# A change to a kernel

A Trainium2 kernel in raw Bass. Each change is traced through the code before it is run; then its result is given, and at the end why.

## The inputs

From the reference program:

~~~python
kernel_name = 'mk_flamingo_gated_d1_seqx_r4_1268f4'
~~~

The reference program's inputs, by name, type and shape:

~~~text
x: float32 [32, 112, 256]
ctx_1024: float32 [32, 375, 256]
g_xattn: float32 [1]
g_ffn: float32 [1]
L0_xattn_ln_m_g: float32 [256]
L0_xattn_ln_m_b: float32 [256]
L0_xattn_ln_l_g: float32 [256]
L0_xattn_ln_l_b: float32 [256]
L0_xattn_Wq: float32 [256, 1024]
L0_xattn_Wkv: float32 [256, 2048]
L0_xattn_Wout: float32 [1024, 256]
L0_ffn_gate_w: float32 [256, 8]
L0_ffn_w1: float32 [8, 256, 1024]
L0_ffn_b1: float32 [8, 1024]
L0_ffn_w2: float32 [8, 1024, 256]
L0_ffn_b2: float32 [8, 256]
~~~

## The kernel

This version passes the check below. Parts that the changes do not touch are left out, as marked.

~~~python
import concourse.bass as bass
from concourse import mybir
from contextlib import ExitStack
F32 = mybir.dt.float32
F32R = mybir.dt.float32r
F16 = mybir.dt.float16
I32 = mybir.dt.int32
U32 = mybir.dt.uint32
ALU = mybir.AluOpType
ACT = mybir.ActivationFunctionType
AX = mybir.AxisListType
NB, LQ, LC, D = 32, 112, 375, 256
H, DH = 16, 64
LK = LC + LQ
LKP = LK + LK % 2
KD = D // 128
CT, CP = 3, LC // 3
NP = H // 2
KT = 4
INNER = H * DH
E, TOPK, F = 8, 2, 1024
EPS = 1e-5
ROWS = 256
TILES = (NB * LQ * TOPK + E * (ROWS - 1)) // ROWS
X_SCALE = 1024.0
P_SHIFT = 14 * 0.6931471805599453
V_SCALE = 2.0 ** -23
PS = 4
# ... lines 29 to 35 stand in the diff
def is_batch(b):
    return 0 <= b < NB
def units_of(t):
    b, j = span(t)
# ... lines 40 to 49 stand in the diff
def attention(nc, x, ctx_in, g_x, ln_m_g, ln_m_b, ln_l_g, ln_l_b, wq, wkv, wout, gate_w, x2_out, xn_out, top_v, top_i, ident, w1, w2, peaks):
    with ExitStack() as st:
        sb = lambda name, shape, dt=F32: st.enter_context(nc.sbuf_tensor(name, shape, dt))
        sem = lambda name: st.enter_context(nc.semaphore(name))
        bank = lambda name: st.enter_context(nc.psum_tensor(name, [128, 512], F32))
        wkv_hi = sb("wkv_hi", [128, KD, 2 * INNER], F16)
        wkv_lo = sb("wkv_lo", [128, KD, 2 * INNER], F16)
        wq_hi = sb("wq_hi", [128, KD, INNER], F16)
        wq_lo = sb("wq_lo", [128, KD, INNER], F16)
        wout_hi = sb("wout_hi", [128, NP, D], F16)
        wout_lo = sb("wout_lo", [128, NP, D], F16)
        gate_sb = sb("gate_sb", [128, KD, E])
        affine = sb("affine", [128, 4, KD])
# ... lines 63 to 69 left out
        scale_i = sb("att_scale_i", [128, 2, 4], I32)
        scale = scale_i[:, 0].bitcast(F32)
        inverse = scale_i[:, 1].bitcast(F32)
        undo = sb("att_undo", [128, 6])
        ctx_sb = sb("ctx_sb", [128, 2, CT, D])
        x_sb = sb("x_sb", [128, 2, D])
# ... lines 76 to 82 stand in the diff
        kv_hi = sb("kv_hi", [128, 2, KD, LKP], F16)
        kv_lo = sb("kv_lo", [128, 2, KD, LKP], F16)
        q_hi = sb("q_hi", [128, NP, LQ], F32R)
        q_lo = sb("q_lo", [128, NP, LQ], F32R)
        k_hi = sb("k_hi", [128, NP, LKP], F32R)
        k_lo = sb("k_lo", [128, NP, LKP], F32R)
        v_sb = sb("v_sb", [128, 2, KT, H, 2, DH], F16)
        p_f = sb("p_f", [128, 2, 2, 512])
        p_parts = sb("p_parts", [128, PS, 2, 2, 512], F16)
        pt_sb = sb("pt_sb", [128, PS, 16 * LQ + 16], F16)
        neg_max = sb("neg_max", [128, 2, 4])
        shift = sb("shift", [128, 2, 4])
        row_sum = sb("row_sum", [128, 4, 4])
        inv_sum = sb("inv_sum", [128, 4, 4])
        o_sum = sb("o_sum", [128, 2, 4, DH])
        o_f = sb("o_f", [128, 2, 4, DH])
        o_parts = sb("o_parts", [128, 2, 2, INNER], F16)
        ot_sb = sb("ot_sb", [128, 2, 16 * LQ + 16], F16)
        res_sb = sb("res_sb", [128, 2, D])
        x2_sb = sb("x2_sb", [128, 2, D])
        xn_sb = sb("xn_sb", [128, 2, D])
# ... lines 104 to 106 left out
        xnt_sb = sb("xnt_sb", [128, KD, LQ])
# ... lines 108 to 110 left out
        w_part = sb("w_part", [128, 2, 512])
        scores_ps = [bank(f"scores_ps{n}") for n in range(4)]
        proj_ps = [bank("proj_ps0"), bank("proj_ps1")]
        pv_ps = bank("pv_ps")
        tail_ps = bank("tail_ps")
        w_loaded = sem("w_loaded"); wq_loaded = sem("wq_loaded"); wout_loaded = sem("wout_loaded"); small_loaded = sem("small_loaded")
        part_loaded = sem("part_loaded"); peak_done = sem("peak_done"); set_up = sem("set_up"); tanh_done = sem("tanh_done")
        scale_step = sem("scale_step"); peaks_moved = sem("att_peaks_moved"); scales_ready = sem("att_scales_ready")
        w_high = sem("att_w_high"); w_ready = sem("w_ready"); v_cleared = sem("v_cleared")
        ctx_loaded = [sem("ctx_loaded0"), sem("ctx_loaded1")]
        res_loaded = [sem("res_loaded0"), sem("res_loaded1")]
        stats_done = sem("stats_done"); moments_done = sem("moments_done"); pool_step = sem("pool_step")
        norm_done = sem("norm_done")
        proj_done = sem("proj_done")
        kq_high = sem("kq_high"); kq_low = sem("kq_low"); v_high = sem("v_high"); v_low = sem("v_low")
        kv_affine = sem("kv_affine"); kvhi_done = sem("kvhi_done"); kvlo_done = sem("kvlo_done")
        scores_done = sem("scores_done"); max_done = sem("max_done"); bias_done = sem("bias_done"); exp_done = sem("exp_done")
        p_high = sem("p_high"); p_low = sem("p_low"); p_moved = [sem(f"p_moved{n}") for n in range(PS)]
        pv_done = sem("pv_done"); inv_done = sem("inv_done"); o_summed = sem("o_summed"); o_scaled = sem("o_scaled"); o_high = sem("o_high"); o_low = sem("o_low")
        o_moved = [sem("o_moved0"), sem("o_moved1")]
        out_done = sem("out_done"); x2_done = sem("x2_done"); stats2_done = sem("stats2_done"); rstd2_done = sem("rstd2_done")
        xn_done = sem("xn_done"); xnt_done = sem("xnt_done"); xnt_copied = sem("xnt_copied"); logits_done = sem("logits_done")
        logits_copied = sem("logits_copied"); top_done = sem("top_done"); stored = [sem("stored0"), sem("stored1")]
        block = st.enter_context(nc.Block())
        v_flat = v_sb[:, :, :, :, :, :].rearrange("p a b c e d -> p (a b c e d)").bitcast(F32)
        stage = v_flat[:, 0:KD * 2 * INNER].rearrange("p (k n) -> p k n", k=KD)
        stage_q = v_flat[:, KD * 2 * INNER:KD * 3 * INNER].rearrange("p (k n) -> p k n", k=KD)
        stage_out = v_flat[:, KD * 3 * INNER:KD * 3 * INNER + NP * D].rearrange("p (j n) -> p j n", j=NP)
        def unit_ready(kind, index):
            n = UNIT_NUMBER[kind, index]
            return n + 1, proj_ps[n % 2]
# ... lines 142 to 153 stand in the diff
                s = b % 2
                sp.dma_start(ctx_sb[0:CP, s], ctx_in[b].rearrange("(t p) d -> p t d", p=CP)).then_inc(ctx_loaded[s], 16)
                sp.dma_start(x_sb[0:LQ, s], x[b]).then_inc(ctx_loaded[s], 16)
            load(0)
            for k in range(KD):
                sp.dma_start(stage[:, k], wkv[k * 128:(k + 1) * 128]).then_inc(w_loaded, 16)
            for n, a in enumerate((ln_m_g, ln_m_b, ln_l_g, ln_l_b)):
                sp.dma_start(affine[:, n, :], a.rearrange("(k p) -> p k", p=128), allow_slow_non_contiguous=True).then_inc(small_loaded, 16)
            sp.dma_start(tanh_g[:, :], g_x.partition_broadcast(128)).then_inc(small_loaded, 16)
            sp.dma_start(gate_sb[:, :, :], gate_w.rearrange("(k p) e -> p k e", p=128)).then_inc(small_loaded, 16)
            sp.dma_start(stage_q, wq.rearrange("(k p) n -> p k n", p=128)).then_inc(wq_loaded, 16)
            sp.dma_start(stage_out, wout.rearrange("(j p) n -> p j n", p=128)).then_inc(wout_loaded, 16)
            load(1)
            for t in STEPS:
                b, j = span(t)
                for p in (t - 2, t - 1):
                    if t % 2 == 1 or not is_pair(p):
                        continue
                    s = p % PS
                    sp.wait_ge(p_low, 2 * p + 2)
                    if p >= PS:
                        sp.wait_ge(pv_done, p - PS + 1)
                    sp.dma_start_transpose(pt_sb[:, s, 0:16 * LQ].rearrange("p (n q) -> p n q", q=LQ),
                                           p_parts[0:LQ, s].rearrange("p h a n -> p (h a n)")).then_inc(p_moved[s], 16)
                ob = out_batch(t, NP + 5)
                if ob is not None:
                    s = ob % 2
                    sp.wait_ge(o_low, 4 * ob + 4)
                    if ob >= 2:
# ... lines 183 to 191 stand in the diff
                    for n, w in enumerate((w1, w2)):
                        rows = w.rearrange("e a b -> (e a) b")
                        each = rows.shape[0] // NB
# ... lines 195 to 205 stand in the diff
                    sp.dma_start(x2_out[ob], x2_sb[0:LQ, s]).then_inc(stored[s], 16)
                    sp.wait_ge(xn_done, ob + 1)
                    sp.dma_start(xn_out[ob], xn_sb[0:LQ, s]).then_inc(stored[s], 16)
            for s in stored:
                sp.wait_ge(s, NB // 2 * 32)
        @block.gpsimd
        def _(pool):
            pool.memset(ident[:, :], 0.0).then_inc(pool_step, 1)
            pool.memset(half[:, :], -0.5).then_inc(pool_step, 1)
            pool.wait_ge(pool_step, 2)
            pool.affine_select(out=ident[:, :], in_=ident[:, :], compare_op=ALU.not_equal, fill=1.0, base=0,
                               pattern=[[-1, 128]], channel_multiplier=1).then_inc(pool_step, 1)
            pool.memset(kv_f[:, :, LK:LKP], 0.0).then_inc(pool_step, 1)
            pool.memset(ones[:, :], 1.0).then_inc(pool_step, 1)
            pool.memset(moments[:, :, :], 1.0).then_inc(pool_step, 1)
            pool.memset(eps[:, :], EPS).then_inc(pool_step, 1)
            pool.wait_ge(pool_step, 7)
            pool.sem_inc(set_up, 1)
            for s in range(PS):
# ... lines 225 to 246 stand in the diff
                    pool.tensor_tensor(p_parts[0:LQ, p % PS, h, 1, 0:LK], p_f[0:LQ, p % 2, h, 0:LK], p_parts[0:LQ, p % PS, h, 0, 0:LK], ALU.subtract).then_inc(p_low, 1)
            def o_low_of(g):
                b, n = g // 4, g % 4
                pool.wait_ge(o_high, g + 1)
                pool.tensor_tensor(o_parts[0:LQ, b % 2, 1, 4 * DH * n:4 * DH * (n + 1)], o_f[0:LQ, g % 2].rearrange("p h d -> p (h d)"),
                                   o_parts[0:LQ, b % 2, 0, 4 * DH * n:4 * DH * (n + 1)], ALU.subtract).then_inc(o_low, 1)
            for t in STEPS:
                b, j = span(t)
                g = (t - LAG - 2) // 2
                if t % 2 == 0 and is_pair(t - 2):
                    p_low_of(t - 2)
                if t % 2 == 0 and 0 <= g < PAIRS // 2:
                    pool.wait_ge(o_summed, g + 1)
                    pool.wait_ge(inv_done, g + 1)
                    if g >= 2:
                        pool.wait_ge(o_high, g - 1)
# ... lines 263 to 300 stand in the diff
                    pool.wait_ge(rstd2_done, 2 * ob + 1)
                    pool.tensor_tensor(rstd2[0:LQ, 1:2], rstd2[0:LQ, 0:1], half[0:LQ, 0:1], ALU.pow).then_inc(rstd2_done, 1)
        @block.scalar
        def _(act):
            act.wait_ge(small_loaded, 16 * 6)
            act.activation(tanh_g[:, :], tanh_g[:, :], ACT.Tanh).then_inc(tanh_done, 1)
# ... lines 307 to 314 stand in the diff
                    if p >= 2:
                        act.wait_ge(p_low, 2 * (p - 2) + 2)
                n = 2 * (p % 2) + h
                act.activation(p_f[0:LQ, p % 2, h, 0:LK], scores_ps[n][0:LQ, 0:LK], ACT.Exp, bias=shift[0:LQ, p // 2 % 2, n:n + 1],
                               accum_out=row_sum[0:LQ, p // 2 % 4, n:n + 1]).then_inc(exp_done, 1)
            def p_high_of(p):
                if p >= PS:
                    act.wait_ge(p_moved[p % PS], 16 * (p // PS))
                for h in range(2):
                    act.wait_ge(exp_done, 2 * p + h + 1)
                    act.activation(p_parts[0:LQ, p % PS, h, 0, 0:LK], p_f[0:LQ, p % 2, h, 0:LK], ACT.Copy).then_inc(p_high, 1)
# ... lines 326 to 334 stand in the diff
                    act.activation(q_hi[:, 4 * n:4 * n + 4], ps[:, 0:4 * LQ].rearrange("p (m q) -> p m q", m=4), ACT.Copy,
# ... lines 336 to 362 stand in the diff
                    done, ps = unit_ready("V", t + NP)
                    act.wait_ge(proj_done, done)
                    c, half_ = j % KT, j // KT
                    rows = 128 if c < KT - 1 else LKP - 128 * (KT - 1)
                    if b in (-1, 0) and j == 0:
# ... lines 368 to 373 stand in the diff
                    p_high_of(t - 1)
        @block.vector
        def _(dve):
            dve.wait_ge(set_up, 1)
            n_step = [0]
# ... lines 379 to 382 left out
            def weight_scales():
                flat = lambda a: a.rearrange("p k n -> p (k n)")
                dve.wait_ge(small_loaded, 16 * 6)
                dve.tensor_reduce(peak[:, 3:4], affine[:, 0:4:2, :], AX.XY, ALU.max, apply_absolute_value=True)
                dve.tensor_reduce(peak[:, 4:5], affine[:, 1:4:2, :], AX.XY, ALU.max, apply_absolute_value=True)
                dve.wait_ge(w_loaded, 32)
                dve.tensor_reduce(peak[:, 0:1], flat(stage), AX.X, ALU.max, apply_absolute_value=True)
                dve.wait_ge(wq_loaded, 16)
                dve.tensor_reduce(peak[:, 1:2], flat(stage_q), AX.X, ALU.max, apply_absolute_value=True)
                dve.wait_ge(wout_loaded, 16)
                then(dve.tensor_reduce(peak[:, 2:3], flat(stage_out), AX.X, ALU.max, apply_absolute_value=True))
                dve.sem_inc(peaks_moved, 1)
                dve.wait_ge(peaks_moved, 2)
                then(dve.tensor_reduce(peak_t[:, :], tail_ps[0:5, 0:128], AX.X, ALU.max))
# ... lines 397 to 399 left out
                then(dve.tensor_copy(peak_e[:, :], tail_ps[:, 128:133]))
                then(dve.scalar_tensor_tensor(out=peak_e[:, 3:4], in0=peak_e[:, 3:4], scalar=16.0, in1=peak_e[:, 4:5], op0=ALU.mult, op1=ALU.add))
                then(dve.tensor_scalar(exponent[:, 0], peak_e[:, 0:4].bitcast(I32), 23, None, ALU.arith_shift_right))
                then(dve.tensor_scalar(exponent[:, 1], exponent[:, 0], -1.0, 268.0, ALU.mult, ALU.add))
                then(dve.tensor_scalar(exponent[:, 2], exponent[:, 1], 156.0, None, ALU.min))
                then(dve.tensor_scalar(exponent[:, 3], exponent[:, 2], -1.0, 254.0, ALU.mult, ALU.add))
                then(dve.tensor_scalar(scale_i[:, :, :], exponent[:, 2:4], float(2 ** 23), None, ALU.mult))
                dve.sem_inc(scales_ready, 1)
                then(dve.tensor_scalar(affine[:, :, :].rearrange("p a k -> p (a k)"), affine[:, :, :].rearrange("p a k -> p (a k)"), scale[:, 3:4], None, ALU.mult))
                then(dve.tensor_tensor(undo[:, 2:3], inverse[:, 3:4], inverse[:, 0:1], ALU.mult))
                then(dve.tensor_scalar(undo[:, 3:4], undo[:, 2:3], inverse[:, 2:3], 1.0 / V_SCALE, ALU.mult, ALU.mult))
                then(dve.tensor_scalar(undo[:, 4:5], undo[:, 2:3], inverse[:, 3:4], float(DH) ** -0.5, ALU.mult, ALU.mult))
                then(dve.tensor_scalar(undo[:, 0:1], undo[:, 4:5], inverse[:, 1:2], None, ALU.mult))
                dve.wait_ge(tanh_done, 1)
                then(dve.tensor_scalar(undo[:, 1:2], undo[:, 3:4], tanh_g[:, :], None, ALU.mult))
                dve.sem_inc(scales_ready, 1)
            def split_kv_weights():
# ... lines 417 to 431 stand in the diff
                dve.tensor_reduce(neg_max[0:LQ, p // 2 % 2, n:n + 1], scores_ps[n][0:LQ, 0:LK], AX.X, ALU.max, negate=True).then_inc(max_done, 1)
            def bias(p):
                n = 2 * (p % 2)
                dve.wait_ge(max_done, 2 * p + 2)
                dve.tensor_scalar(shift[0:LQ, p // 2 % 2, n:n + 2], neg_max[0:LQ, p // 2 % 2, n:n + 2], P_SHIFT, None, ALU.add).then_inc(bias_done, 1)
# ... lines 437 to 458 stand in the diff
                    dve.scalar_tensor_tensor(out=q_lo[:, 4 * n:4 * n + 4], in0=ps[:, 0:4 * LQ].rearrange("p (m q) -> p m q", m=4), scalar=undo[:, 0:1],
                                             in1=q_hi[:, 4 * n:4 * n + 4].bitcast(F32), op0=ALU.mult, op1=ALU.subtract).then_inc(kq_low, 1)
                if t % 2 == 0 and is_pair(t):
                    maximum(t, 0)
                    maximum(t, 1)
# ... lines 464 to 467 left out
                if is_pair(t + NP):
                    done, ps = unit_ready("K", t + NP)
                    dve.wait_ge(kq_high, kq_count("K", t + NP))
                    dve.tensor_tensor(k_lo[:, j], ps[:, 0:LKP], k_hi[:, j].bitcast(F32), ALU.subtract).then_inc(kq_low, 1)
                    done, ps = unit_ready("V", t + NP)
                    dve.wait_ge(v_high, t + NP + 1)
                    c, half_ = j % KT, j // KT
                    rows = 128 if c < KT - 1 else LKP - 128 * (KT - 1)
# ... lines 476 to 506 stand in the diff
                    dve.wait_ge(res_loaded[s], 16 * (ob // 2 + 1))
                    if ob >= 2:
                        dve.wait_ge(stored[s], 32 * (ob // 2))
                    dve.scalar_tensor_tensor(out=x2_sb[0:LQ, s], in0=tail_ps[0:LQ, 0:D], scalar=undo[0:LQ, 1:2], in1=res_sb[0:LQ, s],
                                             op0=ALU.mult, op1=ALU.add).then_inc(x2_done, 1)
                    dve.wait_ge(x2_done, ob + 1)
# ... lines 513 to 527 stand in the diff
                    dve.max_index(max_i[0:LQ, :], max_v[0:LQ, :], logits_sb[0:LQ, :]).then_inc(top_done, 1)
                    dve.wait_ge(top_done, 2 * ob + 2)
                    dve.tensor_copy(top_v[0:LQ, ob], max_v[0:LQ, 0:TOPK])
                    dve.tensor_copy(top_i[0:LQ, ob], max_i[0:LQ, 0:TOPK])
        @block.tensor
        def _(pe):
            pe.wait_ge(set_up, 1)
            pe.wait_ge(peaks_moved, 1)
            nc.tensor.transpose(tail_ps[0:5, 0:128], peak[:, :], ident[:, :]).then_inc(peaks_moved, 1)
            pe.wait_ge(peaks_moved, 3)
            nc.tensor.matmul(tail_ps[:, 128:133], ones[0:5, :], peak_diag[:, :], start=True, stop=True).then_inc(peaks_moved, 1)
            def take(kind, index):
                n = UNIT_NUMBER[kind, index]
                if n >= 2:
                    old, i = UNITS[n - 2]
                    if old in ("K", "Q"):
# ... lines 544 to 546 left out
                    else:
                        pe.wait_ge(kv_affine, i + 1)
                return proj_ps[n % 2]
            def three(out, lhs, rhs):
                n = 0
                for k in range(KD):
                    for a, c in ((0, 0), (0, 1), (1, 0)):
                        last = nc.tensor.matmul(out, lhs(a, k), rhs(c, k), start=(n == 0), stop=(n == 3 * KD - 1))
                        n += 1
                return last
            for t in STEPS:
                b, j = span(t)
                s1 = (b + 1) % 2
                if t % 2 == 0 and is_pair(t):
# ... lines 561 to 566 left out
                    for p in (t, t + 1):
                        for n, (qq, kk) in enumerate(((q_hi, k_hi), (q_hi, k_lo), (q_lo, k_hi))):
                            for h in range(2):
                                rows = slice(64 * h, 64 * h + 64)
                                last = nc.tensor.matmul(scores_ps[2 * (p % 2) + h][0:LQ, 0:LKP], qq[rows, p % NP], kk[rows, p % NP], start=(n == 0), stop=(n == 2))
                                if n == 2:
                                    last.then_inc(scores_done, 1)
                if is_pair(t + NP):
                    if j == 0:
                        pe.wait_ge(kvlo_done, 2 * (b + 1) + 2)
                        if b == -1:
                            pe.wait_ge(w_ready, 2)
                    ps = take("K", t + NP)
                    three(ps[:, 0:LKP], lambda a, k: (wkv_hi, wkv_lo)[a][:, k, j * 128:j * 128 + 128],
                          lambda c, k: (kv_hi, kv_lo)[c][:, s1, k]).then_inc(proj_done, 1)
                    c_, half_ = j % KT, j // KT
                    rows = 128 if c_ < KT - 1 else LKP - 128 * (KT - 1)
                    ps = take("V", t + NP)
                    three(ps[0:rows, :], lambda a, k: (kv_hi, kv_lo)[a][:, s1, k, c_ * 128:c_ * 128 + rows],
                          lambda c, k: (wkv_hi, wkv_lo)[c][:, k, INNER + half_ * 512:INNER + half_ * 512 + 512]).then_inc(proj_done, 1)
                p = t - LAG
                if is_pair(p):
                    pb, pj = span(p)
                    s, sv = p % PS, pb % 2
                    pe.wait_ge(p_moved[s], 16 * (p // PS + 1))
                    if pj == 0:
                        pe.wait_ge(v_low, NP * (pb + 1))
                    if p % 2 == 0 and p >= 2:
                        pe.wait_ge(o_summed, p // 2)
                    for h in range(2):
                        n = 2 * pj + h
                        at = 128 * (2 * (p % 2) + h)
                        block_of = lambda a, c: pt_sb[:, s, ((2 * h + a) * KT + c) * LQ:((2 * h + a) * KT + c) * LQ + 128]
                        for a, c in ((0, 0), (1, 0), (1, 1), (1, 2), (1, 3), (0, 1), (0, 2), (0, 3)):
                            if a == 0:
                                last = nc.tensor.matmul(pv_ps[:, at:at + 128], block_of(0, c), v_sb[:, sv, c, n].rearrange("p a d -> p (a d)"), start=(c == 0), stop=(c == KT - 1))
# ... lines 603 to 609 stand in the diff
                        pe.wait_ge(w_ready, 4)
                    pe.wait_ge(o_moved[s], 16 * (ob // 2 + 1))
                    if ob >= 1:
                        pe.wait_ge(logits_copied, ob)
                    for i in range(NP):
# ... lines 615 to 642 stand in the diff
                    for m in range(4):
                        i = 4 * n + m
                        last = three(ps[:, m * LQ:(m + 1) * LQ], lambda a, k: (wq_hi, wq_lo)[a][:, k, i * 128:i * 128 + 128],
                                     lambda c, k: (kv_hi, kv_lo)[c][:, s1, k, LC:LK])
                    last.then_inc(proj_done, 1)
def routed_ffn(nc, g_x, w1, b1, w2, b2, x2_in, xn_in, out, y_rows, top_v, top_i, peaks):
    NTOK = NB * TOPK
    with ExitStack() as st:
        sb = lambda name, shape, dt=F32: st.enter_context(nc.sbuf_tensor(name, shape, dt))
        sem = lambda name: st.enter_context(nc.semaphore(name))
        bank = lambda name: st.enter_context(nc.psum_tensor(name, [128, 512], F32))
        KF = F // 128
        w1_hi = sb("w1_hi", [128, KD, E, F], F16)
        w1_lo = sb("w1_lo", [128, KD, E, F], F16)
        w2_hi = sb("w2_hi", [128, KF, E, D], F16)
        w2_lo = sb("w2_lo", [128, KF, E, D], F16)
        space = sb("space", [128, NB + 4, D])
        N_HALF = 2 * TILES
# ... lines 661 to 663 left out
        x_sb = space[:, 0:4].rearrange("p (s a) d -> p s a d", s=2)
# ... lines 665 to 675 left out
        b2_sb = sb("b2_sb", [128, E, D])
# ... lines 677 to 685 left out
        scale = scale_i[:, 0].bitcast(F32)
# ... lines 687 to 723 left out
        step = sem("step"); counted = sem("counted"); ratio_ready = sem("ratio_ready"); act_done = sem("act_done")
# ... lines 725 to 857 left out
        def _(act):
# ... lines 859 to 870 left out
            def body(t):
                if t.has(1):
                    e1 = expert(act, t, 1)
                    for m in range(4):
# ... lines 875 to 877 left out
                        for c in range(2):
                            last = act.activation(g_sb[:, m % 2, c], h_ps[m][:, c * ROWS:c * ROWS + ROWS], ACT.Gelu,
# ... lines 880 to 883 left out
        def _(dve):
# ... lines 885 to 897 left out
            L = slice(0, LQ)
# ... lines 899 to 927 left out
            for e in range(E):
                last = dve.tensor_scalar(onehot[L, e], top_f[L, :, :], float(e), None, ALU.is_equal)
# ... lines 930 to 942 left out
            for e in range(E):
                last = dve.tensor_tensor_scan(slot[L, e], ones[L, 0:NB], total[L, e], slot_start[L, e:e + 1], ALU.mult, ALU.add)
# ... lines 945 to 948 left out
            for k in range(TOPK):
                last = dve.tensor_tensor(picked[L, k], slot[L, :, :], onehot[L, :, k], ALU.mult)
            then(last)
            for k in range(TOPK):
                last = dve.tensor_reduce(slot_f[L, k], picked[L, k].rearrange("p e b -> p b e"), AX.X, ALU.add)
# ... lines 954 to 1003 left out
            def body(t):
# ... lines 1005 to 1007 left out
                if t.has(2):
                    s = t.at % 2
                    dve.wait_ge(xt_done, t(1, 3))
                    rows = xt_ps[:, :].rearrange("p (k t) -> p k t", k=KD)
# ... lines 1012 to 1037 left out
        def _(pe):
# ... lines 1039 to 1045 left out
            rows = member[0:LQ, :, :].rearrange("p e b -> p (e b)")
            nc.tensor.matmul(small_ps[0:LQ, 0:E * NB], before_me[0:LQ, 0:LQ], rows, start=True, stop=True)
            nc.tensor.matmul(small_ps[0:LQ, E * NB:2 * E * NB], ones[0:LQ, 0:LQ], rows, start=True, stop=True).then_inc(counted, 1)
            for k in range(TOPK):
                for h in range(2):
# ... lines 1051 to 1053 left out
                    for b in range(NB // 2):
                        last = nc.tensor.matmul(small_ps[:, n * N_HALF:(n + 1) * N_HALF], low_hot[0:LQ, k, h * NB // 2 + b], high_hot[0:LQ, k, h * NB // 2 + b],
# ... lines 1056 to 1061 left out
            def body(t):
                if t.has(1):
# ... lines 1064 to 1066 left out
                    for m in range(4):
                        if t.at >= 0:
                            pe.wait_ge(gelu_done, t(4, m + 1))
                        for c in range(2):
                            f = (m * 2 + c) * 128
                            for k in range(KD):
                                for n, (a, b) in enumerate(PARTS):
                                    last = nc.tensor.matmul(h_ps[m][:, c * ROWS:c * ROWS + ROWS], (w1_hi, w1_lo)[a][:, k, bass.ds(e1, 1), f:f + 128].rearrange("p o f -> p (o f)"),
                                                            (xt_hi, xt_lo)[b][:, s1, k], start=(k == n == 0), stop=(k == KD - 1 and n == 2))
                        last.then_inc(h_done, 1)
                if t.has(2):
# ... lines 1078 to 1080 left out
                    for k in range(KD):
                        for a in range(2):
                            last = nc.tensor.transpose(xt_ps[:, k * ROWS + a * 128:k * ROWS + a * 128 + 128], x_sb[:, t.at % 2, a, k * 128:k * 128 + 128], ident2[:, :])
# ... lines 1084 to 1108 left out
        peaks = st.enter_context(nc.sbuf_tensor("peaks", [128, NB, 2], F32))
# ... lines 1110 to 1116 left out
def kernel(**inputs):
# ... lines 1118 to 1123 left out
    for name in _INS:
        a = _np.ascontiguousarray(inputs[name])
        arrays[f"in_{name}_dram"] = a
        args.append(nc.dram_tensor(f"in_{name}_dram", a.shape, _mybir.dt.from_np(a.dtype), kind="ExternalInput").ap())
    for i, (shape, dtype) in enumerate(_OUTS):
        dt = _mybir.dt.from_np(_np.dtype(dtype))
        args.append(nc.dram_tensor(f"out_{i}_dram", shape, dt, kind="ExternalOutput").ap())
# ... lines 1131 to 1134 left out
~~~

## The check

Each version is built for the chip and then run in the instruction-level simulator with its race detector on. The run must end, and the outputs must be finite and agree with the reference within bounds. A version can fail by a data race, a semaphore race, a deadlock, NaN or inf, wrong values, a read of memory that it has not written, or a refusal by the build. The simulator fills memory that was never written with NaN and refuses most reads of bytes that still belong to an earlier tile.

## Change 1, to the kernel above

~~~diff
--- before.py
+++ after.py
@@ -29,7 +29,7 @@
 LAG = 4
 def span(t):
     return t // NP, t % NP
-STEPS = range(-2 * NP, NB * NP + 2 * NP + 5)
+STEPS = range(-3 * NP, NB * NP + 3 * NP)
 PAIRS = NB * NP
 def is_pair(p):
     return 0 <= p < PAIRS
@@ -40,10 +40,10 @@
     found = []
     if is_pair(t + NP):
         found += [("K", t + NP), ("V", t + NP)]
-    if j in (4, 6) and is_batch(b + 2):
-        found.append(("T", 2 * (b + 2) + (j - 4) // 2))
-    if j in (5, 7) and is_batch(b + 1):
-        found.append(("Q", 2 * (b + 1) + (j - 5) // 2))
+    if j in (2, 4) and is_batch(b + 2):
+        found.append(("T", 2 * (b + 2) + (j - 2) // 2))
+    if j in (3, 7) and is_batch(b + 1):
+        found.append(("Q", 2 * (b + 1) + (j - 3) // 4))
     return found
 UNITS = [u for t in STEPS for u in units_of(t)]
 UNIT_NUMBER = {u: n for n, u in enumerate(UNITS)}
@@ -76,7 +76,7 @@
         norm_sb = sb("norm_sb", [128, CT + 1, D])
         stats = sb("stats", [128, CT + 1, 6])
         moments = sb("moments", [128, CT + 1, 2])
-        rstd = sb("rstd", [128, 4 * (CT + 1)])
+        rstd = sb("rstd", [128, 2, CT + 1])
         half = sb("half", [128, CT + 1])
         eps = sb("eps", [128, CT + 1])
         kv_f = sb("kv_f", [128, KD, LKP])
@@ -142,12 +142,15 @@
         def kq_count(kind, index):
             if kind == "K":
                 b, j = span(index)
-                return 10 * b + j + 1 + (1 if j >= 6 else 0)
+                return 10 * b + j + 1 + (1 if j >= 4 else 0)
             b, h = index // 2, index % 2
-            return 10 * b + (7 if h == 0 else 10)
+            return 10 * b + (5 if h == 0 else 10)
         def out_batch(t, step):
             b, j = span(t - step)
             return b if j == 0 and is_batch(b) else None
+        POOL_BASE, POOL_COUNT = 7 + PS + 2, 4
+        def subtracted(b):
+            return POOL_BASE + POOL_COUNT * (b + 1)
         @block.sync
         def _(sp):
             def load(b):
@@ -183,9 +186,14 @@
                         sp.wait_ge(out_done, ob - 1)
                     sp.dma_start_transpose(ot_sb[:, s, 0:16 * LQ].rearrange("p (n q) -> p n q", q=LQ),
                                            o_parts[0:LQ, s].rearrange("p a n -> p (a n)")).then_inc(o_moved[s], 16)
-                if j == 5 and b + 4 >= 2 and is_batch(b + 4):
-                    sp.wait_ge(norm_done, b + 3)
-                    load(b + 4)
+                if j == 7 and b + 5 >= 2 and is_batch(b + 5):
+                    sp.wait_ge(pool_step, subtracted(b + 3))
+                    load(b + 5)
+                if j == 7 and is_batch(b):
+                    s = b % 2
+                    if b >= 2:
+                        sp.wait_ge(x2_done, b - 1)
+                    sp.dma_start(res_sb[0:LQ, s], x[b]).then_inc(res_loaded[s], 16)
                 if j == 1 and is_batch(b):
                     if b >= 1:
                         sp.wait_ge(peak_done, b)
@@ -195,11 +203,7 @@
                         part = rows[b * each:(b + 1) * each]
                         part = part.rearrange("r (a n) -> (r a) n", n=512) if n == 0 else part.rearrange("(r a) n -> r (a n)", a=2)
                         sp.dma_start(w_part[:, n], part).then_inc(part_loaded, 16)
-                    s = b % 2
-                    if b >= 2:
-                        sp.wait_ge(x2_done, b - 1)
-                    sp.dma_start(res_sb[0:LQ, s], x[b]).then_inc(res_loaded[s], 16)
-                ob = out_batch(t, 2 * NP + 2)
+                ob = out_batch(t, 3 * NP + 1)
                 if ob is not None:
                     s = ob % 2
                     sp.wait_ge(x2_done, ob + 1)
@@ -225,22 +229,8 @@
                 pool.memset(p_parts[0:LQ, s, :, :, LK:512], 0.0).then_inc(pool_step, 1)
             pool.memset(pt_sb[:, :, 16 * LQ:], 0.0).then_inc(pool_step, 1)
             pool.memset(ot_sb[:, :, 16 * LQ:], 0.0).then_inc(pool_step, 1)
-            BASE = 7 + PS + 2
-            pool.wait_ge(pool_step, BASE)
+            pool.wait_ge(pool_step, POOL_BASE)
             pool.sem_inc(set_up, 1)
-            N = CT + 1
-            r = lambda a, k=None: rstd[0:CP, a * N:(a + 1) * N] if k is None else rstd[0:LQ, a * N + CT:a * N + CT + 1]
-            COUNT = 8
-            def normalise(b, op, done):
-                s = b % 2
-                rows_c = ctx_sb[0:CP, s] if op == ALU.subtract else norm_sb[0:CP, 0:CT]
-                rows_l = x_sb[0:LQ, s] if op == ALU.subtract else norm_sb[0:LQ, CT]
-                if op == ALU.subtract:
-                    col_c, col_l = moments[0:CP, 0:CT, 0:1], moments[0:LQ, CT, 0:1]
-                else:
-                    col_c, col_l = rstd[0:CP, CT + 1:2 * CT + 1][:, :, None], rstd[0:LQ, 2 * CT + 1:2 * CT + 2]
-                pool.tensor_tensor(norm_sb[0:CP, 0:CT], rows_c, col_c.broadcast_to((CP, CT, D)), op)
-                pool.tensor_tensor(norm_sb[0:LQ, CT], rows_l, col_l.broadcast_to((LQ, D)), op).then_inc(done, 1)
             def p_low_of(p):
                 for h in range(2):
                     pool.wait_ge(p_high, 2 * p + h + 1)
@@ -263,38 +253,44 @@
                     pool.tensor_tensor(o_f[0:LQ, g % 2], o_sum[0:LQ, g % 2], inv_sum[0:LQ, g % 4, :, None].broadcast_to((LQ, 4, DH)), ALU.mult).then_inc(o_scaled, 1)
                 if t % 2 == 0 and is_pair(t - 1):
                     p_low_of(t - 1)
+                nb = b + 2
+                if j in (4, 6) and is_batch(nb):
+                    k = (j - 4) // 2
+                    pool.wait_ge(kvhi_done, 2 * nb + k + 1)
+                    pool.tensor_tensor(kv_lo[:, nb % 2, k], kv_f[:, k], kv_hi[:, nb % 2, k], ALU.subtract).then_inc(kvlo_done, 1)
                 if t % 2 == 0 and 0 <= g < PAIRS // 2:
                     o_low_of(g)
-                nb = b + 2
                 if j == 1 and is_batch(nb):
-                    step = lambda n: BASE + COUNT * nb + n
+                    pool.wait_ge(pool_step, subtracted(nb))
+                    pool.tensor_tensor(norm_sb[0:CP, 0:CT], norm_sb[0:CP, 0:CT], rstd[0:CP, 1, 0:CT, None].broadcast_to((CP, CT, D)), ALU.mult)
+                    pool.tensor_tensor(norm_sb[0:LQ, CT], norm_sb[0:LQ, CT], rstd[0:LQ, 1, CT:CT + 1].broadcast_to((LQ, D)), ALU.mult).then_inc(norm_done, 1)
+                nb = b + 3
+                if j == 3 and is_batch(nb):
+                    first = POOL_BASE + POOL_COUNT * nb
                     pool.wait_ge(moments_done, nb + 1)
-                    pool.tensor_tensor(r(0), moments[0:CP, :, 1], eps[0:CP, :], ALU.add).then_inc(pool_step, 1)
-                    pool.wait_ge(pool_step, step(1))
-                    pool.tensor_tensor(r(1), r(0), half[0:CP, :], ALU.pow).then_inc(pool_step, 1)
-                    pool.wait_ge(pool_step, step(2))
-                    pool.tensor_tensor(r(2, 1), r(1, 1), r(1, 1), ALU.mult).then_inc(pool_step, 1)
-                    pool.wait_ge(pool_step, step(3))
-                    pool.tensor_tensor(r(3, 1), r(2, 1), moments[0:LQ, CT:CT + 1, 1], ALU.mult).then_inc(pool_step, 1)
-                    pool.wait_ge(pool_step, step(4))
-                    pool.tensor_tensor(r(2, 1), r(3, 1), eps[0:LQ, 0:1], ALU.add).then_inc(pool_step, 1)
-                    pool.wait_ge(pool_step, step(5))
-                    pool.tensor_tensor(r(3, 1), r(2, 1), half[0:LQ, 0:1], ALU.pow).then_inc(pool_step, 1)
-                    pool.wait_ge(pool_step, step(6))
-                    pool.tensor_tensor(r(1, 1), r(1, 1), r(3, 1), ALU.mult).then_inc(pool_step, 1)
-                if j == 3 and is_batch(nb):
-                    pool.wait_ge(pool_step, BASE + COUNT * nb + 7)
+                    pool.tensor_scalar(rstd[0:CP, 0, 0:CT], moments[0:CP, 0:CT, 1], EPS, None, ALU.add).then_inc(pool_step, 1)
+                    pool.tensor_scalar(rstd[0:CP, 0, CT:CT + 1], moments[0:CP, CT:CT + 1, 1], 1.0 + EPS, EPS * EPS, ALU.mult, ALU.add).then_inc(pool_step, 1)
+                    pool.wait_ge(pool_step, first + 2)
+                    pool.tensor_tensor(rstd[0:CP, 1], rstd[0:CP, 0], half[0:CP, :], ALU.pow).then_inc(pool_step, 1)
+                if j == 5 and is_batch(nb):
+                    s = nb % 2
+                    pool.wait_ge(pool_step, POOL_BASE + POOL_COUNT * nb + 3)
                     if nb >= 1:
                         pool.wait_ge(kv_affine, 2 * nb)
-                    normalise(nb, ALU.subtract, pool_step)
-                if j == 3 and is_batch(nb):
-                    pool.wait_ge(pool_step, BASE + COUNT * nb + 8)
-                    normalise(nb, ALU.mult, norm_done)
-                if j in (5, 7) and is_batch(nb):
-                    k = (j - 5) // 2
-                    pool.wait_ge(kvhi_done, 2 * nb + k + 1)
-                    pool.tensor_tensor(kv_lo[:, nb % 2, k], kv_f[:, k], kv_hi[:, nb % 2, k], ALU.subtract).then_inc(kvlo_done, 1)
-                ob = out_batch(t, 2 * NP)
+                    pool.tensor_tensor(norm_sb[0:CP, 0:CT], ctx_sb[0:CP, s], moments[0:CP, 0:CT, 0:1].broadcast_to((CP, CT, D)), ALU.subtract)
+                    pool.tensor_tensor(norm_sb[0:LQ, CT], x_sb[0:LQ, s], moments[0:LQ, CT, 0:1].broadcast_to((LQ, D)), ALU.subtract).then_inc(pool_step, 1)
+                if t == -NP - 1:
+                    pool.wait_ge(w_ready, 2)
+                    pool.wait_ge(kvlo_done, 2)
+                    pool.memset(v_sb[96:128, 0, KT - 1], 0.0).then_inc(v_cleared, 1)
+                    pool.wait_ge(v_cleared, 1)
+                if t == -1:
+                    pool.wait_ge(w_ready, 4)
+                    pool.wait_ge(kvlo_done, 4)
+                    pool.wait_ge(pool_step, subtracted(2))
+                    pool.memset(v_sb[96:128, 1, KT - 1], 0.0).then_inc(v_cleared, 1)
+                    pool.wait_ge(v_cleared, 2)
+                ob = out_batch(t, NP + 15)
                 if ob is not None:
                     pool.wait_ge(stats2_done, 2 * ob + 2)
                     pool.tensor_tensor(rstd2[0:LQ, 0:1], moments2[0:LQ, 1:2], eps[0:LQ, 0:1], ALU.add).then_inc(rstd2_done, 1)
@@ -307,8 +303,6 @@
             act.wait_ge(scales_ready, 1)
             for k in range(KD):
                 act.activation(wkv_hi[:, k], stage[:, k], ACT.Copy, scale=scale[:, 0:1]).then_inc(w_high, 1)
-            act.activation(wq_hi[:, :, :], stage_q, ACT.Copy, scale=scale[:, 1:2]).then_inc(w_high, 1)
-            act.activation(wout_hi[:, :, :], stage_out, ACT.Copy, scale=scale[:, 2:3]).then_inc(w_high, 1)
             def exponential(p, h):
                 if h == 0:
                     act.wait_ge(bias_done, p + 1)
@@ -326,9 +320,12 @@
             for t in STEPS:
                 b, j = span(t)
                 qb = b if j == 0 else b + 1
+                if t == -NP - 2:
+                    act.activation(wq_hi[:, :, :], stage_q, ACT.Copy, scale=scale[:, 1:2]).then_inc(w_high, 1)
+                    act.activation(wout_hi[:, :, :], stage_out, ACT.Copy, scale=scale[:, 2:3]).then_inc(w_high, 1)
                 if t == 0:
                     act.wait_ge(set_up, 2)
-                if j in (0, 6) and is_batch(qb):
+                if j in (0, 4) and is_batch(qb):
                     n = 1 if j == 0 else 0
                     done, ps = unit_ready("Q", 2 * qb + n)
                     act.wait_ge(proj_done, done)
@@ -336,27 +333,20 @@
                                    scale=undo[:, 0:1]).then_inc(kq_high, 1)
                 if t % 2 == 0 and is_pair(t - 1):
                     p_high_of(t - 1)
-                g = (t - LAG - 2) // 2
-                if t % 2 == 0 and 0 <= g < PAIRS // 2:
-                    ob, n = g // 4, g % 4
-                    act.wait_ge(o_scaled, g + 1)
-                    if n == 0 and ob >= 2:
-                        act.wait_ge(o_moved[ob % 2], 16 * (ob // 2))
-                    act.activation(o_parts[0:LQ, ob % 2, 0, 4 * DH * n:4 * DH * (n + 1)], o_f[0:LQ, g % 2].rearrange("p h d -> p (h d)"), ACT.Copy).then_inc(o_high, 1)
+                ob = out_batch(t, 3 * NP + 2)
+                if ob is not None:
+                    act.wait_ge(xnt_done, ob + 1)
+                    act.activation(xnt_sb[:, :, :], tail_ps[:, 0:KD * LQ].rearrange("p (k q) -> p k q", k=KD), ACT.Copy).then_inc(xnt_copied, 1)
                 if t % 2 == 1 and is_pair(t):
                     exponential(t, 0)
                 if is_pair(t + NP):
                     done, ps = unit_ready("K", t + NP)
                     act.wait_ge(proj_done, done)
                     act.activation(k_hi[:, j], ps[:, 0:LKP], ACT.Copy).then_inc(kq_high, 1)
-                if j in (5, 7) and is_batch(b + 2):
-                    k = (j - 5) // 2
+                if j in (3, 5) and is_batch(b + 2):
+                    k = (j - 3) // 2
                     act.wait_ge(kv_affine, 2 * (b + 2) + k + 1)
                     act.activation(kv_hi[:, b % 2, k], kv_f[:, k], ACT.Copy).then_inc(kvhi_done, 1)
-                ob = out_batch(t, 2 * NP + 3)
-                if ob is not None:
-                    act.wait_ge(xnt_done, ob + 1)
-                    act.activation(xnt_sb[:, :, :], tail_ps[:, 0:KD * LQ].rearrange("p (k q) -> p k q", k=KD), ACT.Copy).then_inc(xnt_copied, 1)
                 if is_pair(t):
                     exponential(t, t % 2)
                 if is_pair(t + NP):
@@ -368,6 +358,13 @@
                         act.wait_ge(v_cleared, b + 2)
                     act.activation(v_sb[0:rows, (b + 1) % 2, c, 8 * half_:8 * half_ + 8, 0], ps[0:rows, :].rearrange("p (n d) -> p n d", d=DH),
                                    ACT.Copy, scale=V_SCALE).then_inc(v_high, 1)
+                g = (t - LAG - 2) // 2
+                if t % 2 == 0 and 0 <= g < PAIRS // 2:
+                    ob, n = g // 4, g % 4
+                    act.wait_ge(o_scaled, g + 1)
+                    if n == 0 and ob >= 2:
+                        act.wait_ge(o_moved[ob % 2], 16 * (ob // 2))
+                    act.activation(o_parts[0:LQ, ob % 2, 0, 4 * DH * n:4 * DH * (n + 1)], o_f[0:LQ, g % 2].rearrange("p h d -> p (h d)"), ACT.Copy).then_inc(o_high, 1)
                 if t % 2 == 0 and is_pair(t):
                     exponential(t, 1)
                 if t % 2 == 1 and is_pair(t - 1):
@@ -417,15 +414,12 @@
                 for k in range(KD):
                     dve.wait_ge(w_high, k + 1)
                     dve.scalar_tensor_tensor(out=wkv_lo[:, k], in0=stage[:, k], scalar=scale[:, 0:1], in1=wkv_hi[:, k], op0=ALU.mult, op1=ALU.subtract).then_inc(w_ready, 1)
-                dve.wait_ge(w_ready, 2)
-                dve.memset(v_sb[96:128, 0, KT - 1], 0.0).then_inc(v_cleared, 1)
-            def split_other_weights():
+            def split_q_weights():
                 dve.wait_ge(w_high, 3)
                 dve.scalar_tensor_tensor(out=wq_lo[:, :, :], in0=stage_q, scalar=scale[:, 1:2], in1=wq_hi[:, :, :], op0=ALU.mult, op1=ALU.subtract).then_inc(w_ready, 1)
+            def split_out_weights():
                 dve.wait_ge(w_high, 4)
                 dve.scalar_tensor_tensor(out=wout_lo[:, :, :], in0=stage_out, scalar=scale[:, 2:3], in1=wout_hi[:, :, :], op0=ALU.mult, op1=ALU.subtract).then_inc(w_ready, 1)
-                dve.wait_ge(w_ready, 4)
-                dve.memset(v_sb[96:128, 1, KT - 1], 0.0).then_inc(v_cleared, 1)
             def maximum(p, h):
                 n = 2 * (p % 2) + h
                 dve.wait_ge(scores_done, 2 * p + h + 1)
@@ -437,22 +431,16 @@
             for t in STEPS:
                 b, j = span(t)
                 nb = b + 2
-                if t == -2 * NP + 1:
+                if t == -3 * NP + 2:
                     weight_scales()
-                if t == -2 * NP + 2:
+                if t == -NP - 3:
                     split_kv_weights()
-                if t == -2 * NP + 7:
-                    split_other_weights()
-                if j in (5, 7) and is_batch(nb):
-                    k = (j - 5) // 2
-                    done, ps = unit_ready("T", 2 * nb + k)
-                    dve.wait_ge(proj_done, done)
-                    if nb >= 1:
-                        dve.wait_ge(kvlo_done, 2 * nb + k - 1)
-                    dve.tensor_scalar(kv_f[:, k, 0:LC], ps[:, 0:LC], affine[:, 0, k:k + 1], affine[:, 1, k:k + 1], ALU.mult, ALU.add)
-                    dve.tensor_scalar(kv_f[:, k, LC:LK], ps[:, LC:LK], affine[:, 2, k:k + 1], affine[:, 3, k:k + 1], ALU.mult, ALU.add).then_inc(kv_affine, 1)
+                if t == -NP + 2:
+                    split_q_weights()
+                if t == -2:
+                    split_out_weights()
                 qb = b if j == 0 else b + 1
-                if j in (0, 6) and is_batch(qb):
+                if j in (0, 4) and is_batch(qb):
                     n = 1 if j == 0 else 0
                     done, ps = unit_ready("Q", 2 * qb + n)
                     dve.wait_ge(kq_high, kq_count("Q", 2 * qb + n))
@@ -476,31 +464,22 @@
                     v_of = lambda a: v_sb[0:rows, (b + 1) % 2, c, 8 * half_:8 * half_ + 8, a]
                     dve.scalar_tensor_tensor(out=v_of(1), in0=ps[0:rows, :].rearrange("p (n d) -> p n d", d=DH), scalar=V_SCALE, in1=v_of(0),
                                              op0=ALU.mult, op1=ALU.subtract).then_inc(v_low, 1)
+                if j in (2, 4) and is_batch(nb):
+                    k = (j - 2) // 2
+                    done, ps = unit_ready("T", 2 * nb + k)
+                    dve.wait_ge(proj_done, done)
+                    if nb >= 1:
+                        dve.wait_ge(kvlo_done, 2 * nb + k - 1)
+                    dve.tensor_scalar(kv_f[:, k, 0:LC], ps[:, 0:LC], affine[:, 0, k:k + 1], affine[:, 1, k:k + 1], ALU.mult, ALU.add)
+                    dve.tensor_scalar(kv_f[:, k, LC:LK], ps[:, LC:LK], affine[:, 2, k:k + 1], affine[:, 3, k:k + 1], ALU.mult, ALU.add).then_inc(kv_affine, 1)
+                nb = b + 3
                 if j == 0 and is_batch(nb):
                     s = nb % 2
                     dve.wait_ge(ctx_loaded[s], 32 * (nb // 2 + 1))
-                    if nb >= 1:
-                        dve.wait_ge(norm_done, nb)
                     for n in range(CT + 1):
                         rows = ctx_sb[0:CP, s, n] if n < CT else x_sb[0:LQ, s]
                         dve.bn_stats(stats[0:rows.shape[0], n], rows).then_inc(stats_done, 1)
-                g = (t - LAG - 1) // 2
-                if t % 2 == 1 and 0 <= g < PAIRS // 2:
-                    dve.reciprocal(inv_sum[0:LQ, g % 4], row_sum[0:LQ, g % 4]).then_inc(inv_done, 1)
-                    dve.wait_ge(pv_done, 2 * g + 2)
-                    if g >= 2:
-                        dve.wait_ge(o_scaled, g - 1)
-                    dve.tensor_reduce(o_sum[0:LQ, g % 2], pv_ps[0:LQ, :].rearrange("p (h a d) -> p h d a", h=4, a=2), AX.X, ALU.add).then_inc(o_summed, 1)
-                if j == 1 and is_batch(nb):
-                    dve.wait_ge(stats_done, (CT + 1) * (nb + 1))
-                    for n in range(CT + 1):
-                        rows = CP if n < CT else LQ
-                        last = dve.bn_aggr(moments[0:rows, n], stats[0:rows, n])
-                    last.then_inc(moments_done, 1)
-                if j == 3 and is_batch(b):
-                    dve.wait_ge(part_loaded, 32 * (b + 1))
-                    dve.tensor_reduce(peaks[:, b], w_part[:, :, :], AX.X, ALU.max, apply_absolute_value=True).then_inc(peak_done, 1)
-                ob = out_batch(t, NP + 7)
+                ob = out_batch(t, NP + 14)
                 if ob is not None:
                     s = ob % 2
                     dve.wait_ge(out_done, ob + 1)
@@ -513,15 +492,35 @@
                     dve.bn_stats(stats2[0:LQ, :], x2_sb[0:LQ, s]).then_inc(stats2_done, 1)
                     dve.wait_ge(stats2_done, 2 * ob + 1)
                     dve.bn_aggr(moments2[0:LQ, :], stats2[0:LQ, :]).then_inc(stats2_done, 1)
-                ob = out_batch(t, 2 * NP + 1)
+                ob = out_batch(t, 3 * NP)
                 if ob is not None:
                     s = ob % 2
                     dve.wait_ge(rstd2_done, 2 * ob + 2)
                     dve.tensor_scalar(xn_sb[0:LQ, s], x2_sb[0:LQ, s], moments2[0:LQ, 0:1], rstd2[0:LQ, 1:2], ALU.subtract, ALU.mult).then_inc(xn_done, 1)
-                ob = out_batch(t, 2 * NP + 4)
+                g = (t - LAG - 1) // 2
+                if t % 2 == 1 and 0 <= g < PAIRS // 2:
+                    dve.reciprocal(inv_sum[0:LQ, g % 4], row_sum[0:LQ, g % 4]).then_inc(inv_done, 1)
+                    dve.wait_ge(pv_done, 2 * g + 2)
+                    if g >= 2:
+                        dve.wait_ge(o_scaled, g - 1)
+                    dve.tensor_reduce(o_sum[0:LQ, g % 2], pv_ps[0:LQ, :].rearrange("p (h a d) -> p h d a", h=4, a=2), AX.X, ALU.add).then_inc(o_summed, 1)
+                if j == 1 and is_batch(nb):
+                    dve.wait_ge(stats_done, (CT + 1) * (nb + 1))
+                    if nb >= 1:
+                        dve.wait_ge(pool_step, subtracted(nb - 1))
+                    for n in range(CT + 1):
+                        rows = CP if n < CT else LQ
+                        last = dve.bn_aggr(moments[0:rows, n], stats[0:rows, n])
+                    last.then_inc(moments_done, 1)
+                if j == 5 and is_batch(b):
+                    dve.wait_ge(part_loaded, 32 * (b + 1))
+                    dve.tensor_reduce(peaks[:, b], w_part[:, :, :], AX.X, ALU.max, apply_absolute_value=True).then_inc(peak_done, 1)
+                ob = out_batch(t, 3 * NP + 3)
                 if ob is not None:
                     dve.wait_ge(logits_done, ob + 1)
                     dve.tensor_copy(logits_sb[0:LQ, :], tail_ps[0:LQ, 256:256 + E]).then_inc(logits_copied, 1)
+                ob = out_batch(t, 3 * NP + 6)
+                if ob is not None:
                     dve.wait_ge(logits_copied, ob + 1)
                     dve.max(max_v[0:LQ, :], logits_sb[0:LQ, :]).then_inc(top_done, 1)
                     dve.wait_ge(top_done, 2 * ob + 1)
@@ -603,7 +602,7 @@
                             else:
                                 last = nc.tensor.matmul(pv_ps[:, at:at + DH], block_of(1, c), v_sb[:, sv, c, n, 0], start=False, stop=False)
                     last.then_inc(pv_done, 1)
-                ob = out_batch(t, NP + 6)
+                ob = out_batch(t, NP + 13)
                 if ob is not None:
                     s = ob % 2
                     if ob == 0:
@@ -615,28 +614,28 @@
                         for n, (a, ww) in enumerate(((0, wout_hi), (0, wout_lo), (1, wout_hi))):
                             last = nc.tensor.matmul(tail_ps[:, 0:D], ot_sb[:, s, (NP * a + i) * LQ:(NP * a + i) * LQ + 128], ww[:, i], start=(i == n == 0), stop=(i == NP - 1 and n == 2))
                     last.then_inc(out_done, 1)
-                ob = out_batch(t, 2 * NP + 2)
+                ob = out_batch(t, 3 * NP + 1)
                 if ob is not None:
                     pe.wait_ge(xn_done, ob + 1)
                     for k in range(KD):
                         last = nc.tensor.transpose(tail_ps[:, k * LQ:(k + 1) * LQ], xn_sb[0:LQ, ob % 2, k * 128:(k + 1) * 128], ident[0:LQ, 0:LQ])
                     last.then_inc(xnt_done, 1)
-                ob = out_batch(t, 2 * NP + 3)
+                ob = out_batch(t, 3 * NP + 2)
                 if ob is not None:
                     pe.wait_ge(xnt_copied, ob + 1)
                     for k in range(KD):
                         last = nc.tensor.matmul(tail_ps[0:LQ, 256:256 + E], xnt_sb[:, k], gate_sb[:, k], start=(k == 0), stop=(k == KD - 1))
                     last.then_inc(logits_done, 1)
-                if j in (4, 6) and is_batch(b + 2):
-                    k = (j - 4) // 2
+                if j in (2, 4) and is_batch(b + 2):
+                    k = (j - 2) // 2
                     if k == 0:
                         pe.wait_ge(norm_done, b + 3)
                     ps = take("T", 2 * (b + 2) + k)
                     for n in range(CT):
                         nc.tensor.transpose(ps[:, n * CP:(n + 1) * CP], norm_sb[0:CP, n, k * 128:(k + 1) * 128], ident[0:CP, 0:CP])
                     nc.tensor.transpose(ps[:, LC:LK], norm_sb[0:LQ, CT, k * 128:(k + 1) * 128], ident[0:LQ, 0:LQ]).then_inc(proj_done, 1)
-                if j in (5, 7) and is_batch(b + 1):
-                    n = (j - 5) // 2
+                if j in (3, 7) and is_batch(b + 1):
+                    n = (j - 3) // 4
                     if b == -1 and n == 0:
                         pe.wait_ge(w_ready, 3)
                     ps = take("Q", 2 * (b + 1) + n)
~~~

### Trace

1. Hunks in order.
- `STEPS` becomes -24..279. T units move to j 2,4 and Q units to j 3,7.
- `rstd` is reshaped to [128,2,4]. `kq_count` changes, and `POOL_BASE`/`subtracted` are added.
- sp: `load(b+5)` waits on `pool_step`, the `res_sb` load moves to j 7, and the stores move to +25.
- pool: the rstd chain drops to 4 counts. Subtract moves a batch ahead, kv_lo goes to j 4,6, `v_sb` memsets are added, and rstd2 goes from +16 to +23.
- act: the wq/wout highs go to t=-10, Q to j 0,4, kv_hi to j 3,5. The xnt copy goes to +26 and o_high follows V.
- dve: weight splits move to t=-22,-11,-6,-2, and T to j 2,4. Stats and moments run for b+3. x2 goes from +15 to +22, xn from +17 to +24, logits to +27, top to +30. The o_sum block moves later within its step.
- pe: out +21, xnt +25, logits +26, T j 2,4, Q j 3,7.

2. Unit numbering. PE issues K, V, T, Q within a step, which matches `units_of`. At j=4, K4 reuses V3's bank and V4 reuses Q0's. Q0 is drained at the head of act and dve step 4, before their K4 work. At j=3, V3 reuses T0's bank, and dve finished T0 in step 2. No cycle arises.

3. `kq_count`. From t=-8: K0..K3 give 1..4, Q half 0 gives 5, K4..K7 give 6..9, Q half 1 at t=0 gives 10, and K0 of batch 1 gives 11. The formula gives 1..4, 5, 6..9, 10, 11. The last Q is 10*31+10=320, which is also the total. The score-side waits are left out of the print; no conclusion is drawn from them here.

4. `pool_step`. The preamble counts 7+4+2=13=`POOL_BASE`. Each batch adds two adds, one pow and one subtract, so 4. `subtracted(0)`=17 and `subtracted(31)`=141. Load(2) at t=-17 waits for 17, posted at t=-19, and the dve moments that feed it come at t=-23, before `weight_scales` at -22. No deadlock.

5. Does `norm_sb` get overwritten under PE? Subtract for nb waits `kv_affine` 2*nb, which follows both T units of nb-1. Multiply waits `subtracted(nb)`. The pow that rewrites `rstd[:,1]` waits first+2, posted by pool instructions after the previous multiply. `moments` waits `subtracted(nb-1)`. Closed.

6. Is `stats` safe without the removed `norm_done` wait? For nb=1 the self-waits in `weight_scales` lie between. For nb=2 at t=-8, dve first waits `kq_high` for K0, reached through `w_ready` 2, which dve posted at t=-11 after the aggregation at -15. Closed.

7. Algebra: the latent rows used 1/sqrt(v+eps) times 1/sqrt(v/(v+eps)+eps), whose product is 1/sqrt(v(1+eps)+eps²). The new scalars 1+EPS and EPS*EPS give the same.

8. `v_sb` aliases the stages: slot 0 is floats 0..4095 (`stage`), slot 1 is 4096..8191 (`stage_q`, `stage_out`). The memsets wait `w_ready` 2 and 4, and act waits `v_cleared` 1 at t=-8 and 2 at t=0. `w_ready` 4 comes from dve at t=-2, fed by `w_high` 4 from act at t=-10. The `kvlo_done` 4 it also needs is posted by pool at t=-4 and -2. Closed.

9. kv buffers: dve T at j 2 and 4, act high at 3 and 5, pool low at 4 and 6. `kvlo_done >= 2*nb+k-1` covers `kv_f` reuse. The act write of slot nb%2 follows a T transpose issued after the last Q read of that slot. Closed.

10. Tail: out(ob) at 8ob+21, x2 +22, rstd2 +23, xn +24, transposes +25, logits +26, copy +27, next out +29 waiting `logits_copied`. The last top is at 248+30=278, inside 279. The `res_sb` load at 8b+7 waits x2 of b-2, from 8b+6. Each stored semaphore reaches 512. Closed.

11. `row_sum`. Act writes it by `accum_out=row_sum[...]` in `exponential`. Dve reads it in `dve.reciprocal(inv_sum[0:LQ, g % 4], row_sum[0:LQ, g % 4])`, and `wait_ge(pv_done, 2 * g + 2)` comes after that line. What orders the read behind the exponentials of pairs 2g and 2g+1? For g=0 and g=60 later scores exist. Scores for pairs 2g+4 and 2g+5 reuse the banks that exp read, and dve waits `scores_done` before the reciprocal step 2g+5 (the bank wait itself is in omitted lines).

12. Last trip: g=127 runs at t=259 and reads sums of pairs 254 and 255. The last scores are issued at t=254, so their bank reuse reaches only pairs 252 and 253. The remaining dve waits decide.
- Before the change, xn(30) ran at t=240+17=257 and waited `rstd2_done` 62. Pool posted it at t=256, after `p_low_of(254)` and `p_low_of(255)`, which wait `p_high` 512, and act posts that after `exp_done` 512. That chain ordered the read.
- After the change, xn(30) runs at 264 and x2(30) at 262, both past 259.

13. Dve waits left before t=259 in the new order:
- x2(29) at 254 waits `out_done` 30, on older pairs.
- xn(29) at 256 waits `rstd2_done` 60, posted by pool at t=255. Pool has then done `p_low_of(252)`, `p_low_of(253)` and `o_low_of(124)`. The latter waits act's o_high(124), which sits after `exponential(254, 0)` but before `exponential(254, 1)`.
- o_sum(126) at 257 waits `pv_done` 254, meaning pairs up to 253. Those rest on `p_high_of(253)`, which act issues before either exponential of 254. It also waits `o_scaled` 125, from pool at t=254.
- The logits copy of batch 29 is at t=259 too, but after the reciprocal.
No printed wait covers `exp_done` 510, 511 or 512. Dve is free to read `row_sum[:, 3]` while act still writes it.

14. Could the omitted dve lines close it? Lines 464-467 stand unchanged beside the maxima. Nothing printed suggests an `exp_done` wait there, though those lines are unseen. The engines are ordered only by semaphores, as the Trainium skill's architecture page states.

15. Weighing: steps 2 to 10 close. The fault is the lost ordering of the last reciprocal against the last exponentials. Timing may usually give right numbers, since PE and DMA work precedes o_sum(126), but the race detector should report two unordered accesses to `row_sum`. The forecast is a data race, with doubt left for the omitted lines.

Verdict before the run: it fails with a data race (chance of passing: 32 in 100).

### Result

The version failed with a data race.

~~~text
RaceCondition: Single-core race (core 0)
READ(row_sum) without proper synchronization with prior op WRITE(row_sum) which is Activation instruction #1817, but this READ is only synchronized with Activation instructions through #1816.
Prior Instruction I-7674 : ACT Activation out=[dt.float32@p_f_set+512:[[2048, 112], [1, 487]], dt.float32@row_sum_set+13:[[16, 112], [1, 1]]] in=[dt.float32@scores_ps1_set:[[512, 112], [1, 487]], dt.float32@shift_set+5:[[8, 112], [1, 1]], 1, 0] func=ActivationFunctionType.Exp  update:S[exp_done]++1
Current Instruction I-12181 : DVE Reciprocal out=[dt.float32@inv_sum_set+12:[[16, 112], [1, 4]]] in=[dt.float32@row_sum_set+12:[[16, 112], [1, 4]]]  update:S[inv_done]++1
~~~

## Trying a fix

Step 13 found it. `row_sum+13` is `row_sum[:, 3, 1]`, pair 254's second half, the 510th `exp_done`; instruction #1817 writes it and `dve.reciprocal` reads it at g=127. The existing `pv_done` wait covers both pairs' exponentials, so it belongs before the read.

~~~diff
--- before.py
+++ after.py
@@ -500,6 +500,6 @@
                 g = (t - LAG - 1) // 2
                 if t % 2 == 1 and 0 <= g < PAIRS // 2:
+                    dve.wait_ge(pv_done, 2 * g + 2)
                     dve.reciprocal(inv_sum[0:LQ, g % 4], row_sum[0:LQ, g % 4]).then_inc(inv_done, 1)
-                    dve.wait_ge(pv_done, 2 * g + 2)
                     if g >= 2:
                         dve.wait_ge(o_scaled, g - 1)
~~~

At g=127, `pv_done` 256 follows `p_moved`, `p_low`, `p_high` and `exp_done` 512, so every write is ordered before the read. No count changes. Pool needs `o_summed` before `inv_done`, and it already followed this wait; PV does not need the reciprocal, so no cycle arises. The race showed near the end of the attention steps, so little remains to be hidden there; the later kernel is the main doubt. Chance of passing: 90 in 100.

The patched version passed the check.

The run confirms that taking the existing `pv_done` wait first removes the reported race; nothing else showed in the simulator, and the patched version was not run on a chip. The patch cures the fault without a new wait or count. It orders slightly more than this read needs: the reciprocal can no longer run ahead of the two pairs' PV matmuls. The rest of the change stays.

## Why change 1 failed

The deciding rule is in the Trainium skill's architecture page: engines are ordered only by semaphores. Before the change, the last read was covered by a wait of another stage, xn(30), two steps earlier; nothing at the read itself asked for it. A chip is exposed as well: a Vector read that overtook the write would take an older sum and scale the attention output wrongly. How often timing would allow that is not run.

The trace in hindsight. The forecast was right. Steps 11 to 13 decided it, and they hold. Step 13's limit, `o_high`(124) after `exponential(254, 0)` but before `exponential(254, 1)`, is exactly the message's #1816 against #1817.

Step 11 rested on the left-out bank wait for earlier groups, and step 3 left the score-side waits open. Step 14 doubted whether omitted Vector lines held an `exp_done` wait; the message settles that none covers this read. The patched version keeps the orders that steps 2 to 10 closed, so its pass supports them in the simulator only.

To carry over. When a wait in a software pipeline is moved or removed, recheck every cross-engine access that has no wait of its own, on the last trip as well as in the steady state. An ordering that it borrowed from another stage's wait may be gone, here on the trip where no later iteration replaces it.
